# A change to a kernel

A Trainium2 kernel in raw Bass for eight cores. Each change is traced through the code before it is run; then its result is given, and at the end why.

## The inputs

The reference program's inputs, by name, type and shape, before any split over the cores:

~~~text
L0_attn_x: float32 [4, 4096, 1024]
L0_attn_Wd: float32 [1024, 1024]
L0_attn_bd: float32 [1024]
L0_attn_Wi: float32 [1024, 1024]
L0_attn_bi: float32 [1024]
L0_attn_gamma: float32 [1024]
L0_attn_beta: float32 [1024]
L0_ffn_router_w: float32 [1024, 8]
L0_ffn_w1: float32 [8, 1024, 4096]
L0_ffn_b1: float32 [8, 4096]
L0_ffn_w2: float32 [8, 4096, 1024]
L0_ffn_b2: float32 [8, 1024]
L0_ffn_gamma: float32 [8, 1024]
L0_ffn_beta: float32 [8, 1024]
~~~

## The kernel

This version passes the check below. Parts that the changes do not touch are left out, as marked.

~~~python
import numpy as np
from contextlib import ExitStack
import concourse.bass as bass
import concourse.mybir as mybir
from concourse.bass import IndirectOffsetOnAxis
from concourse.bass_utils import run_bass_kernel_spmd
F32 = mybir.dt.float32
BF16 = mybir.dt.bfloat16
I32 = mybir.dt.int32
U32 = mybir.dt.uint32
AF = mybir.ActivationFunctionType
ALU = mybir.AluOpType
AX = mybir.AxisListType
D = 1024
FC = 8
FF = 4096
E = 8
T_ALL = 4096
T_OWN = 2048
ST = 512
NT = T_ALL // ST
OWN0 = NT // 2
NU = T_ALL // 128
NV = T_OWN // 128
U0 = NU - NV
BLK = 128
NB = (2 * T_OWN + E * (BLK - 1)) // BLK
NCH = 4
CH = 8192
NCA = 3
NXR = 6
NID = 8
XB = 6
IDW = 16
BIG = 1 << 20
SEED = float(0x5F3759DF - 0x400000 - 0x80000000)
EPS1 = 1e-5
EPS2 = 1e-6
MAXB = T_OWN // BLK
C_IOTA, C_THR = 0, 8
C_JJ = C_THR + MAXB - 1
C_JV = C_JJ + NB
C_DP = C_JV + NB
C_WC = C_DP + 1
C_TOK = C_WC + NCH
C_P = C_TOK + NV
C_N = C_P + 1
def constants():
    p = np.arange(128, dtype=np.float32)[:, None]
    c = np.zeros((128, C_N), dtype=np.float32)
    c[:, C_IOTA:C_THR] = np.arange(E)
    c[:, C_THR:C_JJ] = BLK * np.arange(1, MAXB)
    c[:, C_JJ:C_JV] = np.arange(NB)
    c[:, C_JV:C_DP] = BLK * np.arange(NB)
    c[:, C_DP:C_WC] = p + T_OWN
    c[:, C_WC:C_TOK] = p + 128 * np.arange(NCH)
    c[:, C_TOK:C_P] = p + 128 * np.arange(NV)
    c[:, C_P:] = p
    return c
def build_nc():
    nc = bass.Bass("TRN2", target_bir_lowering=False)
    def din(name, shape):
        return nc.dram_tensor(name, shape, F32, kind="ExternalInput").ap()
# ... lines 64 to 70 left out
    rw = din("rw", [128, FC * E])
    w1t = din("w1t", [E * NCH * 128, CH])
    w2t = din("w2t", [E * NCH * 128, CH])
    b1t = din("b1t", [128, 32 * E])
    rowt = din("rowt", [E, 3 * D])
    out = nc.dram_tensor("out", [T_OWN + BLK, D], F32, kind="ExternalOutput").ap()
    xn2d = nc.dram_tensor("xn2_scr", [T_OWN + 128, D], BF16, kind="Internal").ap()
    ids = nc.dram_tensor("ids_scr", [E * T_OWN, IDW], F32, kind="Internal").ap()
# ... lines 79 to 83 left out
    def sem(name):
        return stack.enter_context(nc.semaphore(name))
    def sems(name, n):
        return [sem(f"{name}{i}") for i in range(n)]
    def sb(name, shape, dt, scope=stack):
        return scope.enter_context(nc.sbuf_tensor(name, shape, dt))
# ... lines 90 to 93 left out
    idl, xgl, b1l, rowl, yadd = sems("idl", NID), sems("xgl", NXR), sem("b1l"), sem("rowl"), sem("yadd")
    w1l, w2l = sems("w1l", NCH), sems("w2l", NCH)
    xtt, dimm, stt_, rtt, rtr, rnk, cntm = (
        sem("xtt"), sem("dimm"), sem("stt_"), sem("rtt"), sem("rtr"), sem("rnk"), sem("cntm"))
    tT, w1m, w2m = sem("tT"), sem("w1m"), sem("w2m")
    xnd, xte, diev, xxd, xn2, rte, gsg, gel = (
        sem("xnd"), sem("xte"), sem("diev"), sem("xxd"), sem("xn2"), sem("rte"), sem("gsg"), sem("gel"))
# ... lines 101 to 104 left out
    xTe, psv, yv, b1s = sem("xTe"), sem("psv"), sem("yv"), sem("b1s")
    bta = sems("bta", 2)
    zer, p_seq, rsd, st2, idc = sem("zer"), sem("p_seq"), sem("rsd"), sem("st2"), sem("idc")
# ... lines 108 to 118 left out
    mv_s = [sb(f"mv_s{i}", [128, 2], F32) for i in range(2)]
    mv_m = [sb(f"mv_m{i}", [128, 2], F32) for i in range(2)]
    rss = [sb(f"rss{i}", [128, 1], F32) for i in range(2)]
# ... lines 122 to 149 left out
    idxf = sb("idxf", [128, NB], F32)
    idxx = sb("idxx", [128, NB], I32)
    idxrow = sb("idxrow", [128, NB], I32)
    chg = sb("chg", [128, NB], F32)
    wbase = sb("wbase", [128, NB], F32)
    idxw = sb("idxw", [128, NB * NCH], I32)
    idsb = sb("idsb", [128, NB * 2], F32)
    idxt = sb("idxt", [128, NB], I32)
    idxo = sb("idxo", [128, NB], I32)
    bst2 = sb("bst2", [128, 12], F32)
    mv2 = sb("mv2", [128, 2], F32)
    rs2 = sb("rs2", [128, 1], F32)
    v_h = sb("v_h", [128, 1], F32)
    v_t = sb("v_t", [128, 1], F32)
    w1a = sb("w1a", [128, NCA * CH], BF16)
    pall = stack.enter_context(nc.psum_tensor("pall", [128, 4096], F32))
    def bank(i, n=1):
        return pall[:, i * 512:(i + n) * 512]
    ssm = ExitStack()
    wdi_b = sb("wdi_b", [128, 2 * FC * D], BF16, ssm)
# ... lines 170 to 182 left out
    ones_b = sb("ones_b", [128, 128], BF16, ssm)
    rs1 = sb("rs1", [128, NU], F32, ssm)
    nm1 = sb("nm1", [128, NU], F32, ssm)
    rp1 = sb("rp1", [128, NV], F32, ssm)
    st2c = sb("st2c", [128, 2 * NV], F32, ssm)
    tg = sb("tg", [128, NV * 2 * IDW], F32, ssm)
    bd_c = sb("bd_c", [128, FC], F32, ssm)
    bi_c = sb("bi_c", [128, FC], F32, ssm)
    ssm.close()
    ffn = ExitStack()
    w1b = sb("w1b", [128, (NCH - NCA) * CH], BF16, ffn)
    w2sb = sb("w2sb", [128, NCH * CH], BF16, ffn)
    hT = [sb(f"hT_{i}", [128, 32 * BLK], BF16, ffn) for i in range(2)]
    oh = sb("oh", [128, NB * E], F32, ffn)
    b1a = sb("b1a", [128, 32 * E], F32, ffn)
    b1x = sb("b1x", [128, 32 * E], F32, ffn)
    xrow = [sb(f"xrow_{i}", [128, D], BF16, ffn) for i in range(NXR)]
    xT = [sb(f"xT_{i}", [128, FC * BLK], BF16, ffn) for i in range(2)]
    b1c = [sb(f"b1c_{i}", [128, 32], F32, ffn) for i in range(2)]
    tb = [sb(f"tb_{i}", [128, D], F32, ffn) for i in range(2)]
    rowc = sb("rowc", [128, 3 * D], F32, ffn)
    def tokens_psum(v):
        return bank(4 + 2 * (v % 2), 2).rearrange("p (b f) -> p b f", f=512)
    def w1_chunk(c):
        return w1a[:, c * CH:(c + 1) * CH] if c < NCA else w1b[:, (c - NCA) * CH:(c - NCA + 1) * CH]
    def id_of(j):
        return idsb[:, 2 * j:2 * j + 2]
    def up_psum(i):
        return pall[:, (i % 3) * 512:(i % 3) * 512 + BLK]
    with nc.Block() as block:
        @block.sync
        def _(y):
            def load_x(u):
                if u >= XB:
                    y.wait_ge(xnd, u - XB + 1)
                y.dma_start(x1[u % XB][:], ssm_x[u * 128:(u + 1) * 128, :]).then_inc(xl[u % XB], 16)
            def load_xp(v):
                if v >= 4:
                    y.wait_ge(xo[v % 4], 16 * (v // 4))
                    y.wait_ge(xn2, v - 3)
                u = U0 + v
                y.dma_start(xp[v % 4][:], ssm_x[u * 128:(u + 1) * 128, :]).then_inc(xp_ld[v % 4], 16)
            def store_mid(v):
                y.wait_ge(ymid, v + 1)
                y.dma_start(out[v * 128:(v + 1) * 128, :], xp[v % 4][:]).then_inc(xo[v % 4], 16)
            def store_xn2(v):
                y.wait_ge(xn2, v + 1)
                y.dma_start(xn2d[v * 128:(v + 1) * 128, :], xr[v % 3][:]).then_inc(xns[v % 3], 16)
            for u in range(6):
                load_x(u)
            y.wait_ge(zer, 1)
            y.dma_start(ids.rearrange("(p b a) w -> p b (a w)", p=128, b=4),
                        w1a[:, 0:1024].bitcast(F32).unsqueeze(1).to_broadcast([128, 4, 512])
                        ).then_inc(idz, 16)
            y.dma_start(xn2d[T_OWN:T_OWN + 128, :], w1a[:, 0:1024]).then_inc(idz, 16)
            for u in range(6, 10):
                load_x(u)
            for t in range(NU + 7):
                if t == 4:
                    y.wait_ge(gbl, 32)
                    y.dma_start(out[T_OWN:T_OWN + BLK, :], bet_r[:]).then_inc(dmp, 16)
                if t + 10 < NU:
                    load_x(t + 10)
                if 0 <= t - 22 < NV:
                    store_mid(t - 22)
                if 0 <= t - 19 < NV:
                    load_xp(t - 19)
                if 0 <= t - 23 < NV:
                    store_xn2(t - 23)
            y.wait_ge(stt_, NV)
            y.dma_start(b1a[:], b1t).then_inc(b1l, 16)
        @block.gpsimd
        def _(q):
            chain = [0]
            def then(ins):
                ins.then_inc(p_seq, 1)
                chain[0] += 1
                q.wait_ge(p_seq, chain[0])
            def root(of_mv, eps):
                then(q.tensor_scalar(p_h[:], of_mv[:, 1:2], eps, 0.5, ALU.add, ALU.mult))
                then(q.tensor_scalar(p_y[:].bitcast(I32), p_h[:].bitcast(I32), -0.5, SEED,
                                     ALU.mult, ALU.add))
                for i in range(3):
                    if i:
                        then(q.tensor_scalar(p_y[:], p_t[:], 1.5, p_y[:], ALU.subtract, ALU.mult))
                    then(q.tensor_scalar(p_t[:], p_y[:], p_h[:], p_y[:], ALU.mult, ALU.mult))
            def root_of_states(v):
                q.wait_ge(mvs, v + 1)
                root(mv_s[v % 2], EPS1)
                q.tensor_scalar(rss[v % 2][:], p_t[:], 1.5, p_y[:], ALU.subtract, ALU.mult
                                ).then_inc(rsd, 1)
                q.wait_ge(rsd, v + 1)
            def norm_of_xmid(v):
                to = st2c[:, 2 * v:2 * v + 2]
                q.wait_ge(mvm, v + 1)
                root(mv_m[v % 2], EPS1)
                then(q.tensor_scalar(to[:, 0:1], p_t[:], 1.5, p_y[:], ALU.subtract, ALU.mult))
                q.tensor_scalar(to[:, 1:2], mv_m[v % 2][:, 0:1], -1.0, to[:, 0:1],
                                ALU.mult, ALU.mult).then_inc(st2, 1)
            def add_beta(v):
                if v == 0:
                    q.wait_ge(gbl, 32)
                q.wait_ge(xxd, v + 1)
                q.dma_start(xp[v % 4][:], bet_r[:], accum_op=ALU.add
                            ).then_inc(bta[v % 2], 16)
            pair_rows = q.to_reg(E * T_OWN * IDW // 2 - 1)
            slot_rows, own_rows = q.to_reg(E * T_OWN - 1), q.to_reg(T_OWN + 127)
            w_rows, row_rows, out_rows = (
                q.to_reg(E * NCH * 128 - 1), q.to_reg(E - 1), q.to_reg(T_OWN + BLK - 1))
            def scatter_ids(v):
                q.wait_ge(slv, v + 1)
                q.wait_ge(gsg, v + 1)
                for c in range(2):
                    q.indirect_dma_start(
                        ids, IndirectOffsetOnAxis(slot[:, 2 * v + c:2 * v + c + 1], 0),
                        tg[:, (2 * v + c) * IDW:(2 * v + c + 1) * IDW], None, bounds_check=slot_rows,
                        oob_is_err=False).then_inc(scat, 16)
# ... lines 300 to 313 left out
            q.tensor_scalar(slots, slots, cstf[:, C_P:C_N], float(T_OWN), ALU.add, ALU.add).then_inc(zer, 1)
            def first_w2(i):
                q.dma_start(w2sb[:, i * CH:(i + 1) * CH],
                            w2t[i * 128:(i + 1) * 128, :]
                            ).then_inc(w2p[i], 16)
            for t in range(NU + 10):
                if 2 <= t < 2 + 4 * NCA and t % 4 == 2:
                    c = t // 4
                    if c == 0:
                        q.wait_ge(idz, 32)
                    q.wait_ge(dimm, 4 * t)
                    q.dma_start(w1_chunk(c), w1t[c * 128:(c + 1) * 128, :]).then_inc(w1p, 16)
                if 0 <= t - 22 < NV:
                    norm_of_xmid(t - 22)
                if 0 <= t - 21 < NV:
                    root_of_states(t - 21)
                if 0 <= t - 20 < NV:
                    add_beta(t - 20)
                if 0 <= t - 26 < NV:
                    scatter_ids(t - 26)
                if t == NU + 3:
                    q.wait_ge(dimm, 16 * NT)
                    q.dma_start(w1b[:].rearrange("p (c f) -> p c f", c=NCH - NCA),
                                w1t[NCA * 128:NCH * 128, :].rearrange("(c p) f -> p c f", p=128)
                                ).then_inc(w1q, 16)
                    first_w2(0)
                    first_w2(1)
            q.wait_ge(zer, 3)
            def gather_ids(j):
                q.indirect_dma_start(id_of(j), None, pairs, IndirectOffsetOnAxis(idxx[:, j:j + 1], 0),
                                     bounds_check=pair_rows, oob_is_err=False).then_inc(idl[j % NID], 16)
            def gather_x(j):
                q.wait_ge(idl[j % NID], 16 * (j // NID + 1))
                q.tensor_copy(idxt[:, j:j + 1], id_of(j)[:, 1:2]).then_inc(idc, 1)
                q.wait_ge(idc, j + 1)
                if j >= NXR:
                    q.wait_ge(psv, j - NXR + 1)
                q.indirect_dma_start(xrow[j % NXR][:], None, xn2d, IndirectOffsetOnAxis(idxt[:, j:j + 1], 0),
                                     bounds_check=own_rows, oob_is_err=False).then_inc(xgl[j % NXR], 16)
            def gather_rows(j):
                q.indirect_dma_start(rowc[:], None, rowt,
                                     IndirectOffsetOnAxis(idxrow[:, j:j + 1], 0),
                                     bounds_check=row_rows, oob_is_err=False).then_inc(rowl, 16)
            def add_out(j):
                then(q.tensor_scalar(idxo[:, j:j + 1], id_of(j)[:, 1:2], fil[:, j:j + 1],
                                     dump[:, j:j + 1], ALU.mult, ALU.add))
                q.wait_ge(yv, j + 1)
                if j > 0:
                    q.wait_ge(yadd, 16 * j)
                q.indirect_dma_start(out, IndirectOffsetOnAxis(idxo[:, j:j + 1], 0),
                                     tb[j % 2][:], None, bounds_check=out_rows,
                                     compute_op=ALU.add).then_inc(yadd, 16)
            def gather_w(dst, table, signal, j, c):
                at = j * NCH + c
                q.indirect_dma_start(dst, None, table, IndirectOffsetOnAxis(idxw[:, at:at + 1], 0),
                                     bounds_check=w_rows, oob_is_err=False).then_inc(signal, 16)
            def next_w1(i, c):
                if i + 1 < NB:
                    q.wait_ge(w1m, 32 * i + 8 * c + 8)
                    gather_w(w1_chunk(c), w1t, w1l[c], i + 1, c)
            def next_w2(i, c):
                if 1 <= i < NB:
                    q.wait_ge(w2m, NCH * (i - 1) + c + 1)
                    gather_w(w2sb[:, c * CH:(c + 1) * CH], w2t, w2l[c], i, c)
            q.wait_ge(scat, 32 * NV)
            q.wait_ge(tbx, 1)
            for j in range(3):
                gather_ids(j)
            for i in range(4):
                q.wait_ge(xo[i], 16 * (NV // 4))
            for i in range(3):
                q.wait_ge(xns[i], 16 * ((NV - i + 2) // 3))
            q.wait_ge(dmp, 16)
            gather_x(0)
            gather_x(1)
            first_w2(2)
            first_w2(3)
            gather_x(2)
            for j in range(3, NID):
                gather_ids(j)
            q.wait_ge(tbw, 1)
            for i in range(NB + 2):
                for c in range(NCH):
                    next_w1(i, c)
                    if c == 0:
                        if i + 3 < NB:
                            gather_x(i + 3)
                        if i + NID < NB:
                            gather_ids(i + NID)
                    next_w2(i, c)
                    if c == 1:
                        if i >= 2:
                            add_out(i - 2)
                        if 1 <= i <= NB:
                            gather_rows(i - 1)
            q.wait_ge(yadd, 16 * NB)
        @block.tensor
        def _(t):
            def transpose_x(u):
                t.wait_ge(xnd, u + 1)
                if u > 0:
                    t.wait_ge(xte, u)
                if u >= 28:
                    t.wait_ge(rte, u - 27)
                to = bank(0).bitcast(BF16)
                for kk in range(FC):
                    ins = t.transpose(to[:, kk * 128:(kk + 1) * 128],
                                      xn[u % 2][:, kk * 128:(kk + 1) * 128], ident_b[:])
                ins.then_inc(xtt, 1)
            def products(k, m):
                if k == 0:
                    t.wait_ge(wdi[m], 16)
                for which in range(2):
                    i = 16 * k + 2 * m + which
                    if i >= 2:
                        t.wait_ge(diev, i - 1)
                    for kk in range(FC):
                        at = ((m * 2 + which) * FC + kk) * 128
                        ins = t.matmul(bank(1 + i % 2), wdi_b[:, at:at + 128],
                                       xnT[k % 2][:, kk * ST:(kk + 1) * ST],
                                       start=(kk == 0), stop=(kk == FC - 1))
                    ins.then_inc(dimm, 1)
            def transpose_states(v):
                k, s = OWN0 + v // 4, v % 4
                t.wait_ge(scn, 8 * (k + 1))
                if v >= 2:
                    t.wait_ge(ymid, v - 1)
                to = tokens_psum(v)
                for m in range(FC):
                    at = m * ST + s * 128
                    ins = t.transpose(to[:, m // 4, m % 4 * 128:(m % 4 + 1) * 128],
                                      states[k % 2][:, at:at + 128], ident_f[:])
                ins.then_inc(stt_, 1)
            def transpose_xn2(v):
                t.wait_ge(xn2, v + 1)
                t.wait_ge(xte, min(v + 28, NU))
                if v > 0:
                    t.wait_ge(rte, v)
                to = bank(0).bitcast(BF16)
                for kk in range(FC):
                    ins = t.transpose(to[:, kk * 128:(kk + 1) * 128],
                                      xr[v % 3][:, kk * 128:(kk + 1) * 128], ident_b[:])
                ins.then_inc(rtt, 1)
            def route(v):
                t.wait_ge(rte, v + 1)
                for kk in range(FC):
                    ins = t.matmul(pall[:, 3 * 512:3 * 512 + E], xn2T[v % 2][:, kk * 128:(kk + 1) * 128],
                                   rw_b[:, kk * E:(kk + 1) * E], start=(kk == 0), stop=(kk == FC - 1))
                ins.then_inc(rtr, 1)
            def rank(v):
                t.wait_ge(mvv, v + 1)
                if v > 0:
                    t.wait_ge(slv, v)
                to = pall[:, 3 * 512 + 64:3 * 512 + 64 + E]
                ins = t.matmul(to, lower_b[:], mb[v % 2][:], start=True, stop=(v == 0))
                if v > 0:
                    ins = t.matmul(to, ones_b[:], cum[:], start=False, stop=True)
                ins.then_inc(rnk, 1)
            t.wait_ge(idb, 16)
            for u in range(4):
                transpose_x(u)
            for step in range(NU + 9):
                k, s = step // 4, step % 4
                if step < NU:
                    if s == 0:
                        t.wait_ge(xte, 4 * (k + 1))
# ... lines 480 to 490 left out
                if 0 <= step - 23 < NV:
                    transpose_xn2(step - 23)
                if step < NU:
                    products(k, 2 * s + 1)
                if 0 < step < 3:
                    transpose_x(2 * step + 3)
                elif 3 <= step and step + 5 < NU:
                    transpose_x(step + 5)
                if 0 <= step - 20 < NV:
                    transpose_states(step - 20)
            t.wait_ge(slv, NV)
            t.matmul(pall[:, 3 * 512 + 128:3 * 512 + 128 + E], ones_b[:], cum[:],
                     start=True, stop=True).then_inc(cntm, 1)
            def transpose_block(j):
                t.wait_ge(xgl[j % NXR], 16 * (j // NXR + 1))
                if j > 0:
                    t.wait_ge(xTe, j)
                to = bank(3).bitcast(BF16)
                for kk in range(FC):
                    ins = t.transpose(to[:, kk * BLK:(kk + 1) * BLK],
                                      xrow[j % NXR][:, kk * 128:(kk + 1) * 128], ident_b[:])
                ins.then_inc(tT, 1)
            def up(j, c):
                if c == 0:
                    t.wait_ge(xTe, j + 1)
                if j > 0:
                    t.wait_ge(w1l[c], 16 * j)
                elif c == 0:
                    t.wait_ge(w1p, 16 * NCA)
                elif c == NCA:
                    t.wait_ge(w1q, 16)
                w = w1_chunk(c)
                for m in range(8):
                    i = 32 * j + 8 * c + m
                    if i >= 3:
                        t.wait_ge(gel, i - 2)
                    for kk in range(FC):
                        at = (m * FC + kk) * 128
                        ins = t.matmul(up_psum(i), w[:, at:at + 128],
                                       xT[j % 2][:, kk * BLK:(kk + 1) * BLK],
                                       start=(kk == 0), stop=(kk == FC - 1))
                    ins.then_inc(w1m, 1)
            def down(j, c):
                t.wait_ge(gel, 32 * j + 8 * c + 8)
                if c == 0 and j >= 2:
                    t.wait_ge(psv, j - 1)
                if j > 0:
                    t.wait_ge(w2l[c], 16 * j)
                else:
                    t.wait_ge(w2p[c], 16)
                for kk in range(8 * c, 8 * c + 8):
                    for dh in range(2):
                        at = kk * D + dh * 512
                        ins = t.matmul(bank(4 + 2 * (j % 2) + dh), hT[j % 2][:, kk * BLK:(kk + 1) * BLK],
                                       w2sb[:, at:at + 512], start=(kk == 0), stop=(kk == 31))
                ins.then_inc(w2m, 1)
            transpose_block(0)
            for i in range(NB + 1):
                for c in range(NCH):
                    if i < NB:
                        up(i, c)
                    if i > 0:
                        down(i - 1, c)
                    if c == 2 and i + 1 < NB:
                        transpose_block(i + 1)
        @block.scalar
        def _(s):
            s.dma_start(bd_c[:], bd).then_inc(cst, 16)
            s.dma_start(bi_c[:], bi).then_inc(cst, 16)
            s.dma_start(sel_c[:], sel).then_inc(cst, 16)
            s.dma_start(ident_f[:], ident_dram).then_inc(cst, 16)
            s.dma_start(cstf[:], cst_dram).then_inc(cst, 16)
            s.dma_start(gam_r[:], agam[0].partition_broadcast(128)).then_inc(gbl, 16)
            s.dma_start(bet_r[:], abet[0].partition_broadcast(128)).then_inc(gbl, 16)
            s.wait_ge(v_init, 1)
            s.activation(warm[:], ones8[:, 0:1], AF.Sigmoid)
            def norm_x(u):
                s.wait_ge(sts, u // 4 + 1)
                if u >= 2:
                    s.wait_ge(xtt, u - 1)
                s.activation(xn[u % 2][:], x1[u % XB][:], AF.Identity, bias=nm1[:, u:u + 1],
                             scale=rs1[:, u:u + 1]).then_inc(xnd, 1)
            def keep_xT(u):
                k, sub = u // 4, u % 4
                s.wait_ge(xtt, u + 1)
                if k >= 2:
                    s.wait_ge(dimm, 16 * (k - 1))
                s.activation(
                    xnT[k % 2][:].rearrange("p (kk t) -> p kk t", kk=FC)[:, :, sub * 128:(sub + 1) * 128],
                    bank(0).bitcast(BF16).rearrange("p (kk t) -> p kk t", kk=FC), AF.Copy
                ).then_inc(xte, 1)
            def gate(k, m):
                n = 8 * k + m
                s.wait_ge(dimm, 2 * n + 1)
                if n >= 2:
                    s.wait_ge(scn, n - 1)
                s.activation(dec[n % 2][:], bank(1), AF.Sigmoid, bias=bd_c[:, m:m + 1]
                             ).then_inc(diev, 1)
            def injected(k, m):
                n = 8 * k + m
                s.wait_ge(dimm, 2 * n + 2)
                s.activation(inj[n % 2][:], bank(2), AF.Identity, bias=bi_c[:, m:m + 1]
                             ).then_inc(diev, 1)
            def skip_x(v):
                u = U0 + v
                s.wait_ge(xp_ld[v % 4], 16 * (v // 4 + 1))
                s.activation(xp[v % 4][:], xp[v % 4][:], AF.Identity, bias=nm1[:, u:u + 1],
                             scale=rp1[:, v:v + 1]).then_inc(xxd, 1)
            def norm_xmid(v):
                s.wait_ge(st2, v + 1)
                if v >= 3:
                    s.wait_ge(xns[v % 3], 16 * (v // 3))
                    s.wait_ge(rtt, v - 2)
                s.activation(xr[v % 3][:], xp[v % 4][:], AF.Identity,
                             bias=st2c[:, 2 * v + 1:2 * v + 2], scale=st2c[:, 2 * v:2 * v + 1]
                             ).then_inc(xn2, 1)
            def keep_xn2T(v):
                s.wait_ge(rtt, v + 1)
                if v >= 2:
                    s.wait_ge(rtr, v - 1)
                s.activation(xn2T[v % 2][:], bank(0).bitcast(BF16), AF.Copy).then_inc(rte, 1)
            def gates(v):
                if v == 0:
                    s.wait_ge(v_init, 2)
                s.wait_ge(dv, v + 1)
                s.activation(tg[:, 2 * v * IDW:2 * v * IDW + 1], dgap[:, v:v + 1], AF.Sigmoid)
                s.activation(tg[:, (2 * v + 1) * IDW:(2 * v + 1) * IDW + 1], dgap[:, v:v + 1], AF.Sigmoid, scale=-1.0
                             ).then_inc(gsg, 1)
# ... lines 619 to 623 left out
            s.wait_ge(cst, 80)
            for step in range(NU + 9):
                k, sub = step // 4, step % 4
                if step == 2:
                    keep_xT(5)
                elif 2 < step and step + 4 < NU:
                    keep_xT(step + 4)
                if step < NU:
                    gate(k, 2 * sub)
                if 0 <= step - 20 < NV:
                    skip_x(step - 20)
                if step < NU:
                    injected(k, 2 * sub)
                if 0 < step < 3:
                    norm_x(2 * step + 2)
                    keep_xT(2 * step + 2)
                    norm_x(2 * step + 3)
                elif 3 <= step and step + 5 < NU:
                    norm_x(step + 5)
                if 0 <= step - 23 < NV:
                    keep_xn2T(step - 23)
                if step < NU:
                    gate(k, 2 * sub + 1)
                if 0 <= step - 25 < NV:
                    gates(step - 25)
                if step < NU:
                    injected(k, 2 * sub + 1)
                if 0 <= step - 22 < NV:
                    norm_xmid(step - 22)
            s.activation(warm[:], ones8[:, 0:1], AF.Gelu)
            for i in range(NB):
                s.wait_ge(b1s, i + 1)
                if i >= 2:
                    s.wait_ge(w2m, NCH * (i - 1))
                for m in range(32):
                    s.wait_ge(w1m, 32 * i + m + 1)
                    s.activation(hT[i % 2][:, m * BLK:(m + 1) * BLK], up_psum(32 * i + m), AF.Gelu,
                                 bias=b1c[i % 2][:, m:m + 1]).then_inc(gel, 1)
        @block.vector
        def _(v_):
            done = [None]
            count = {}
            def ends(ins, of=v_seq):
                count[of] = count.get(of, 0) + 1
                ins.then_inc(of, 1)
                done[0] = (of, count[of])
            def after():
                v_.wait_ge(*done[0])
            def moments(src, of_bst, to, signal=v_seq):
                after()
                ends(v_.bn_stats(of_bst[:, 0:6], src[:, 0:512]))
                ends(v_.bn_stats(of_bst[:, 6:12], src[:, 512:1024]))
                after()
                ends(v_.bn_aggr(to, of_bst[:]), signal)
            def moments_of_x(u):
                s = u % 4
                v_.wait_ge(xl[u % XB], 16 * (u // XB + 1))
                moments(x1[u % XB], bst, mv_x[:, 2 * s:2 * s + 2])
            def norms_of_x(g):
                m_ = mv_x[:].rearrange("p (s w) -> p s w", w=2)
                rs, nm = rs1[:, 4 * g:4 * g + 4], nm1[:, 4 * g:4 * g + 4]
                after()
                ends(v_.tensor_scalar(n_h[:], m_[:, :, 1], EPS1, 0.5, ALU.add, ALU.mult))
                after()
                ends(v_.tensor_scalar(n_y[:].bitcast(I32), n_h[:].bitcast(I32), -0.5, SEED,
                                      ALU.mult, ALU.add))
                for i in range(3):
# ... lines 691 to 694 left out
                    after()
                    ends(v_.scalar_tensor_tensor(n_y[:] if i < 2 else rs, n_t[:], 1.5, n_y[:],
                                                 ALU.subtract, ALU.mult))
                after()
                if 4 * g >= U0:
                    ends(v_.tensor_scalar(rp1[:, 4 * g - U0:4 * g - U0 + 4], rs, 1.0, None, ALU.add))
                ends(v_.scalar_tensor_tensor(nm, m_[:, :, 0], -1.0, rs, ALU.mult, ALU.mult), sts)
            def scan(k, m):
                n = 8 * k + m
                if k == OWN0 and m == 0:
                    v_.wait_ge(cst, 80)
                    after()
                    ends(v_.tensor_scalar(carry[:], states[(k - 1) % 2][:, ST - 1::ST], sel_c[:, 0:1],
                                          None, ALU.mult))
                    after()
                if m == 0 and k >= OWN0 + 2:
                    v_.wait_ge(stt_, 4 * (k - OWN0 - 1))
                v_.wait_ge(diev, 2 * n + 2)
                if k == 0:
                    first = 0.0
                elif k == OWN0:
                    first = carry[:, m:m + 1]
                else:
                    first = states[(k - 1) % 2][:, m * ST + ST - 1:m * ST + ST]
                ends(v_.tensor_tensor_scan(states[k % 2][:, m * ST:(m + 1) * ST], dec[n % 2][:],
                                           inj[n % 2][:], first, ALU.mult, ALU.add), scn)
            def moments_of_states(v):
                v_.wait_ge(stt_, v + 1)
                src = tokens_psum(v)
                after()
                ends(v_.bn_stats(bst[:, 0:6], src[:, 0]))
                ends(v_.bn_stats(bst[:, 6:12], src[:, 1]))
                after()
                ends(v_.bn_aggr(mv_s[v % 2][:], bst[:]), mvs)
            def mid(v):
                x = xp[v % 4]
                st = tokens_psum(v)
                def pair(a):
                    return a[:].rearrange("p (b f) -> p b f", b=2)
                after()
                ends(v_.scalar_tensor_tensor(st, st, mv_s[v % 2][:, 0:1], pair(gam_r),
                                             ALU.subtract, ALU.mult))
                v_.wait_ge(bta[v % 2], 16 * (v // 2 + 1))
                v_.wait_ge(rsd, v + 1)
                after()
                ends(v_.scalar_tensor_tensor(pair(x), st, rss[v % 2][:], pair(x), ALU.mult, ALU.add),
                     ymid)
                if v >= 2:
                    v_.wait_ge(st2, v - 1)
                moments(x, bst, mv_m[v % 2][:], mvm)
            def choose(v):
                m_ = m12[v % 2][:].rearrange("p (c e) -> p c e", c=2)
                two = ixf[:, 2 * v:2 * v + 2]
                v_.wait_ge(rtr, v + 1)
                ends(v_.tensor_copy(lg[:], pall[:, 3 * 512:3 * 512 + E]), lgv)
                after()
                ends(v_.max(mx[:], lg[:]))
# ... lines 752 to 754 left out
                ends(v_.tensor_copy(two, ix[:, 0:2]))
                ends(v_.tensor_tensor(dgap[:, v:v + 1], mx[:, 0:1], mx[:, 1:2], ALU.subtract), dv)
                after()
                ends(v_.tensor_tensor(m_, cstf[:, C_IOTA:C_IOTA + E].unsqueeze(1).to_broadcast([128, 2, E]),
# ... lines 759 to 761 left out
            def place(v):
# ... lines 763 to 766 left out
                ends(v_.tensor_tensor(
                    r_, pall[:, 3 * 512 + 64:3 * 512 + 64 + E].unsqueeze(1).to_broadcast([128, 2, E]), m_,
                    ALU.mult))
                after()
                ends(v_.tensor_reduce(rsum[:], r_, AX.X, ALU.add))
                after()
                ends(v_.scalar_tensor_tensor(slot[:, 2 * v:2 * v + 2], ixf[:, 2 * v:2 * v + 2],
                                             float(T_OWN), rsum[:], ALU.mult, ALU.add), slv)
            v_.memset(ones_b[:], 1.0)
            v_.memset(ones8[:], 1.0)
            ends(v_.memset(cum[:], 0.0), v_init)
            for u in range(4):
                moments_of_x(u)
            norms_of_x(0)
            for step in range(NU + 10):
                k, s = step // 4, step % 4
                if 0 <= step - 21 < NV:
                    moments_of_states(step - 21)
                if step < NU:
                    scan(k, 2 * s)
                if 0 < step < 3:
                    moments_of_x(2 * step + 6)
                    moments_of_x(2 * step + 7)
                elif 3 <= step and step + 9 < NU:
                    moments_of_x(step + 9)
                if 0 <= step - 24 < NV:
                    choose(step - 24)
                if 0 <= step - 25 < NV:
                    place(step - 25)
                if step < NU:
                    scan(k, 2 * s + 1)
                if 0 <= step - 21 < NV:
# ... lines 799 to 807 left out
                if step == 0:
                    for u in range(4, 8):
                        moments_of_x(u)
                    norms_of_x(1)
                if s == 2 and step + 9 < NU:
                    norms_of_x((step + 9) // 4)
            def by_block(a):
                return a.unsqueeze(1).to_broadcast([128, NB, E])
            def grid(a):
                return a.rearrange("p (j e) -> p j e", e=E)
            scr = hT[1][:].bitcast(F32)
            le, tj = (scr[:, i * NB * E:(i + 1) * NB * E] for i in range(2))
            cmpe = scr[:, 2 * NB * E:2 * NB * E + E * (MAXB - 1)]
            v_.wait_ge(cntm, 1)
            after()
            ends(v_.tensor_copy(cnt[:], pall[:, 3 * 512 + 128:3 * 512 + 128 + E]))
            after()
            ends(v_.tensor_tensor(cmpe.rearrange("p (e i) -> p e i", e=E),
# ... lines 826 to 846 left out
            ends(v_.tensor_tensor(grid(tj), grid(oh[:]), by_block(cnt[:]), ALU.mult))
            ends(v_.scalar_tensor_tensor(r0[:], exj[:], -float(BLK), cstf[:, C_JV:C_DP], ALU.mult, ALU.add))
            after()
            ends(v_.tensor_reduce(nj[:], grid(tj), AX.X, ALU.add))
            ends(v_.scalar_tensor_tensor(row0[:], ej[:], float(T_OWN), r0[:], ALU.mult, ALU.add))
            after()
            ends(v_.tensor_tensor(rem[:], nj[:], r0[:], ALU.subtract))
            ends(v_.tensor_scalar(idxf[:], row0[:], cstf[:, C_P:C_N], float(IDW // 2), ALU.add, ALU.mult))
            after()
            ends(v_.tensor_scalar(inv[:], rem[:], cstf[:, C_P:C_N], None, ALU.is_le))
            after()
            ends(v_.scalar_tensor_tensor(idxx[:], inv[:], float(BIG), idxf[:], ALU.mult, ALU.add), tbx)
            ends(v_.tensor_tensor(chg[:, 1:NB], ej[:, 1:NB], ej[:, 0:NB - 1], ALU.subtract))
            ends(v_.tensor_copy(idxrow[:, 0:1], ej[:, 0:1]))
            after()
# ... lines 862 to 865 left out
            ends(v_.tensor_scalar(dump[:], inv[:], cstf[:, C_DP:C_WC], None, ALU.mult))
            ends(v_.scalar_tensor_tensor(wbase[:, 1:NB], ej[:, 1:NB], float(NCH * 128), chg[:, 1:NB],
                                         ALU.mult, ALU.add))
            after()
            ends(v_.tensor_tensor(
                idxw[:].rearrange("p (j c) -> p j c", c=NCH)[:, 1:NB],
                wbase[:, 1:NB].unsqueeze(2).to_broadcast([128, NB - 1, NCH]),
                cstf[:, C_WC:C_TOK].unsqueeze(1).to_broadcast([128, NB - 1, NCH]), ALU.add), tbw)
            def bias_of(j):
                if j == 0:
                    v_.wait_ge(b1l, 16)
                if j >= 2:
                    v_.wait_ge(gel, 32 * (j - 1))
                after()
                ends(v_.tensor_tensor(b1x[:].rearrange("p (m e) -> p m e", e=E),
                                      b1a[:].rearrange("p (m e) -> p m e", e=E),
                                      oh[:, j * E:(j + 1) * E].unsqueeze(1).to_broadcast([128, 32, E]),
                                      ALU.mult))
                after()
                ends(v_.tensor_reduce(b1c[j % 2][:], b1x[:].rearrange("p (m e) -> p m e", e=E), AX.X,
                                      ALU.add), b1s)
            def keep_block(j):
                v_.wait_ge(tT, j + 1)
                if j >= 2:
                    v_.wait_ge(w1m, 32 * (j - 1))
                ends(v_.tensor_copy(xT[j % 2][:], bank(3).bitcast(BF16)), xTe)
            def residual(j):
                after()
                ends(v_.tensor_tensor(tb[j % 2][:], bank(4 + 2 * (j % 2), 2), rowc[:, 0:D], ALU.add))
                after()
                ends(v_.tensor_tensor(tb[j % 2][:], tb[j % 2][:], xrow[j % NXR][:], ALU.add), psv)
            def normalise(j):
                y = rs2[:]
                moments(tb[j % 2], bst2, mv2[:])
                after()
                ends(v_.tensor_scalar(v_h[:], mv2[:, 1:2], EPS2, 0.5, ALU.add, ALU.mult))
                ends(v_.scalar_tensor_tensor(tb[j % 2][:], tb[j % 2][:], mv2[:, 0:1], rowc[:, D:2 * D],
                                             ALU.subtract, ALU.mult))
                after()
                ends(v_.tensor_scalar(y.bitcast(I32), v_h[:].bitcast(I32), -0.5, SEED, ALU.mult, ALU.add))
                for _ in range(3):
                    after()
                    ends(v_.scalar_tensor_tensor(v_t[:], y, v_h[:], y, ALU.mult, ALU.mult))
                    after()
                    ends(v_.scalar_tensor_tensor(y, v_t[:], 1.5, y, ALU.subtract, ALU.mult))
                after()
                ends(v_.scalar_tensor_tensor(tb[j % 2][:], tb[j % 2][:], y, rowc[:, 2 * D:3 * D], ALU.mult, ALU.add))
                after()
                ends(v_.tensor_scalar(tb[j % 2][:], tb[j % 2][:], id_of(j)[:, 0:1], None, ALU.mult), yv)
            def finish(j):
                v_.wait_ge(w2m, NCH * (j + 1))
                v_.wait_ge(rowl, 16 * (j + 1))
                if j >= 2:
                    v_.wait_ge(yadd, 16 * (j - 1))
                residual(j)
                normalise(j)
            bias_of(0)
            keep_block(0)
            for i in range(NB + 2):
                if i >= 2:
                    finish(i - 2)
                if i + 1 < NB:
                    bias_of(i + 1)
                    keep_block(i + 1)
            after()
    ffn.close()
    stack.close()
    nc.finalize()
    return nc
_NC_CACHE = [None]
def kernel(L0_attn_x, L0_attn_Wd, L0_attn_bd, L0_attn_Wi, L0_attn_bi,
           L0_attn_gamma, L0_attn_beta, L0_ffn_router_w, L0_ffn_w1, L0_ffn_b1,
           L0_ffn_w2, L0_ffn_b2, L0_ffn_gamma, L0_ffn_beta):
    def f32(a):
        return np.asarray(a, dtype=np.float32)
    def columns(a):
        return np.ascontiguousarray(f32(a).reshape(FC, 128).T)
    x = np.ascontiguousarray(f32(L0_attn_x))
    B, T, _ = x.shape
    wdi = np.stack([f32(L0_attn_Wd), f32(L0_attn_Wi)]).reshape(2, FC, 128, FC, 128).transpose(3, 2, 0, 1, 4)
    w1 = f32(L0_ffn_w1).reshape(E, FC, 128, NCH, 8, 128).transpose(0, 3, 2, 4, 1, 5)
    w2 = f32(L0_ffn_w2).reshape(E, NCH, 8, 128, D).transpose(0, 1, 3, 2, 4)
    common = {
        "WdWi": np.ascontiguousarray(wdi).reshape(FC * 128, 2 * D),
# ... lines 950 to 953 left out
        "rw": np.ascontiguousarray(
            f32(L0_ffn_router_w).reshape(FC, 128, E).transpose(1, 0, 2)).reshape(128, FC * E),
        "w1t": np.ascontiguousarray(w1).reshape(E * NCH * 128, CH),
        "w2t": np.ascontiguousarray(w2).reshape(E * NCH * 128, CH),
        "b1t": np.ascontiguousarray(f32(L0_ffn_b1).reshape(E, 32, 128).transpose(2, 1, 0)).reshape(128, 32 * E),
        "rowt": np.ascontiguousarray(
# ... lines 960 to 962 left out
    for c in range(8):
        b, h = c // 2, c % 2
        own = x[b, h * T_OWN:(h + 1) * T_OWN, :]
        prefix = x[b, 0:T_OWN, :] if h == 1 else own
        im = dict(common)
        im["ssm_x"] = np.ascontiguousarray(np.concatenate([prefix, own], axis=0))
        im["sel"] = np.full((128, 1), 1.0 if h == 1 else 0.0, dtype=np.float32)
        in_maps.append(im)
    if _NC_CACHE[0] is None:
# ... lines 972 to 978 left out
~~~

## The check

Each version is built for the chip and then run in the instruction-level simulator with its race detector on. The run must end, and the outputs must be finite and agree with the reference within bounds. A version can fail by a data race, a semaphore race, a deadlock, NaN or inf, wrong values, a read of memory that it has not written, or a refusal by the build. The simulator fills memory that was never written with NaN and refuses most reads of bytes that still belong to an earlier tile.

## Change 1, to the kernel above

~~~diff
--- before.py
+++ after.py
@@ -28,7 +28,8 @@
 NCH = 4
 CH = 8192
 NCA = 3
-NXR = 6
+VR = 10
+NXR = 7
 NID = 8
 XB = 6
 IDW = 16
@@ -192,7 +193,7 @@
     ffn = ExitStack()
     w1b = sb("w1b", [128, (NCH - NCA) * CH], BF16, ffn)
     w2sb = sb("w2sb", [128, NCH * CH], BF16, ffn)
-    hT = [sb(f"hT_{i}", [128, 32 * BLK], BF16, ffn) for i in range(2)]
+    hT = [sb(f"hT_{i}", [128, 32 * BLK], BF16, ffn) for i in range(3)]
     oh = sb("oh", [128, NB * E], F32, ffn)
     b1a = sb("b1a", [128, 32 * E], F32, ffn)
     b1x = sb("b1x", [128, 32 * E], F32, ffn)
@@ -208,7 +209,7 @@
     def id_of(j):
         return idsb[:, 2 * j:2 * j + 2]
     def up_psum(i):
-        return pall[:, (i % 3) * 512:(i % 3) * 512 + BLK]
+        return pall[:, (i % 3) * 512 + (i // 3 % 2) * BLK:(i % 3) * 512 + (i // 3 % 2 + 1) * BLK]
     with nc.Block() as block:
         @block.sync
         def _(y):
@@ -325,19 +326,17 @@
                     q.dma_start(w1_chunk(c), w1t[c * 128:(c + 1) * 128, :]).then_inc(w1p, 16)
                 if 0 <= t - 22 < NV:
                     norm_of_xmid(t - 22)
-                if 0 <= t - 21 < NV:
+                if 0 <= t - 21 < VR:
                     root_of_states(t - 21)
                 if 0 <= t - 20 < NV:
                     add_beta(t - 20)
                 if 0 <= t - 26 < NV:
                     scatter_ids(t - 26)
-                if t == NU + 3:
+                if t == NU + 1:
                     q.wait_ge(dimm, 16 * NT)
                     q.dma_start(w1b[:].rearrange("p (c f) -> p c f", c=NCH - NCA),
                                 w1t[NCA * 128:NCH * 128, :].rearrange("(c p) f -> p c f", p=128)
                                 ).then_inc(w1q, 16)
-                    first_w2(0)
-                    first_w2(1)
             q.wait_ge(zer, 3)
             def gather_ids(j):
                 q.indirect_dma_start(id_of(j), None, pairs, IndirectOffsetOnAxis(idxx[:, j:j + 1], 0),
@@ -372,9 +371,9 @@
                     q.wait_ge(w1m, 32 * i + 8 * c + 8)
                     gather_w(w1_chunk(c), w1t, w1l[c], i + 1, c)
             def next_w2(i, c):
-                if 1 <= i < NB:
-                    q.wait_ge(w2m, NCH * (i - 1) + c + 1)
-                    gather_w(w2sb[:, c * CH:(c + 1) * CH], w2t, w2l[c], i, c)
+                if 2 <= i <= NB:
+                    q.wait_ge(w2m, NCH * (i - 2) + c + 1)
+                    gather_w(w2sb[:, c * CH:(c + 1) * CH], w2t, w2l[c], i - 1, c)
             q.wait_ge(scat, 32 * NV)
             q.wait_ge(tbx, 1)
             for j in range(3):
@@ -386,13 +385,13 @@
             q.wait_ge(dmp, 16)
             gather_x(0)
             gather_x(1)
-            first_w2(2)
-            first_w2(3)
             gather_x(2)
+            for i in range(4):
+                first_w2(i)
             for j in range(3, NID):
                 gather_ids(j)
             q.wait_ge(tbw, 1)
-            for i in range(NB + 2):
+            for i in range(NB + 3):
                 for c in range(NCH):
                     next_w1(i, c)
                     if c == 0:
@@ -402,10 +401,10 @@
                             gather_ids(i + NID)
                     next_w2(i, c)
                     if c == 1:
-                        if i >= 2:
-                            add_out(i - 2)
-                        if 1 <= i <= NB:
-                            gather_rows(i - 1)
+                        if i >= 3:
+                            add_out(i - 3)
+                        if 2 <= i <= NB + 1:
+                            gather_rows(i - 2)
             q.wait_ge(yadd, 16 * NB)
         @block.tensor
         def _(t):
@@ -522,8 +521,8 @@
                 w = w1_chunk(c)
                 for m in range(8):
                     i = 32 * j + 8 * c + m
-                    if i >= 3:
-                        t.wait_ge(gel, i - 2)
+                    if i >= 6:
+                        t.wait_ge(gel, i - 5)
                     for kk in range(FC):
                         at = (m * FC + kk) * 128
                         ins = t.matmul(up_psum(i), w[:, at:at + 128],
@@ -541,16 +540,16 @@
                 for kk in range(8 * c, 8 * c + 8):
                     for dh in range(2):
                         at = kk * D + dh * 512
-                        ins = t.matmul(bank(4 + 2 * (j % 2) + dh), hT[j % 2][:, kk * BLK:(kk + 1) * BLK],
+                        ins = t.matmul(bank(4 + 2 * (j % 2) + dh), hT[j % 3][:, kk * BLK:(kk + 1) * BLK],
                                        w2sb[:, at:at + 512], start=(kk == 0), stop=(kk == 31))
                 ins.then_inc(w2m, 1)
             transpose_block(0)
-            for i in range(NB + 1):
+            for i in range(NB + 2):
                 for c in range(NCH):
                     if i < NB:
                         up(i, c)
-                    if i > 0:
-                        down(i - 1, c)
+                    if i >= 2:
+                        down(i - 2, c)
                     if c == 2 and i + 1 < NB:
                         transpose_block(i + 1)
         @block.scalar
@@ -653,11 +652,11 @@
             s.activation(warm[:], ones8[:, 0:1], AF.Gelu)
             for i in range(NB):
                 s.wait_ge(b1s, i + 1)
-                if i >= 2:
-                    s.wait_ge(w2m, NCH * (i - 1))
+                if i >= 3:
+                    s.wait_ge(w2m, NCH * (i - 2))
                 for m in range(32):
                     s.wait_ge(w1m, 32 * i + m + 1)
-                    s.activation(hT[i % 2][:, m * BLK:(m + 1) * BLK], up_psum(32 * i + m), AF.Gelu,
+                    s.activation(hT[i % 3][:, m * BLK:(m + 1) * BLK], up_psum(32 * i + m), AF.Gelu,
                                  bias=b1c[i % 2][:, m:m + 1]).then_inc(gel, 1)
         @block.vector
         def _(v_):
@@ -726,6 +725,18 @@
                 ends(v_.bn_stats(bst[:, 6:12], src[:, 1]))
                 after()
                 ends(v_.bn_aggr(mv_s[v % 2][:], bst[:]), mvs)
+            def root_of_states(v):
+                y = rs2[:]
+                after()
+                ends(v_.tensor_scalar(v_h[:], mv_s[v % 2][:, 1:2], EPS1, 0.5, ALU.add, ALU.mult))
+                after()
+                ends(v_.tensor_scalar(y.bitcast(I32), v_h[:].bitcast(I32), -0.5, SEED, ALU.mult, ALU.add))
+                for i in range(3):
+                    after()
+                    ends(v_.scalar_tensor_tensor(v_t[:], y, v_h[:], y, ALU.mult, ALU.mult))
+                    after()
+                    ends(v_.scalar_tensor_tensor(y if i < 2 else rss[v % 2][:], v_t[:], 1.5, y,
+                                                 ALU.subtract, ALU.mult))
             def mid(v):
                 x = xp[v % 4]
                 st = tokens_psum(v)
@@ -735,7 +746,8 @@
                 ends(v_.scalar_tensor_tensor(st, st, mv_s[v % 2][:, 0:1], pair(gam_r),
                                              ALU.subtract, ALU.mult))
                 v_.wait_ge(bta[v % 2], 16 * (v // 2 + 1))
-                v_.wait_ge(rsd, v + 1)
+                if v < VR:
+                    v_.wait_ge(rsd, v + 1)
                 after()
                 ends(v_.scalar_tensor_tensor(pair(x), st, rss[v % 2][:], pair(x), ALU.mult, ALU.add),
                      ymid)
@@ -782,6 +794,8 @@
                 k, s = step // 4, step % 4
                 if 0 <= step - 21 < NV:
                     moments_of_states(step - 21)
+                    if step - 21 >= VR:
+                        root_of_states(step - 21)
                 if step < NU:
                     scan(k, 2 * s)
                 if 0 < step < 3:
@@ -921,9 +935,9 @@
                 normalise(j)
             bias_of(0)
             keep_block(0)
-            for i in range(NB + 2):
-                if i >= 2:
-                    finish(i - 2)
+            for i in range(NB + 3):
+                if i >= 3:
+                    finish(i - 3)
                 if i + 1 < NB:
                     bias_of(i + 1)
                     keep_block(i + 1)
~~~

### Trace

1. The hunks in order.
 - Constants: `VR = 10` is new; `NXR` goes 6→7 (one more `xgl` semaphore, one more `xrow`).
 - `hT` goes from two buffers to three.
 - `up_psum(i)` uses bank `i % 3` and half `i // 3 % 2`.
 - GpSimd: `root_of_states` only for v < 10; the `w1b` load moves to t = 33; `first_w2(0..3)` are issued after `gather_x(2)`.
 - `next_w2`, `add_out`, `gather_rows` and the loop bound shift by one block.
 - Tensor: `up` waits `gel` >= i-5; `down(i - 2, c)` replaces `down(i - 1, c)`; `hT[j % 3]`.
 - Scalar: `hT[i % 3]`, with `w2m` >= 4(i-2).
 - Vector: its own `root_of_states` for v >= 10; the `rsd` wait only for v < VR; `finish(i - 3)`.

2. Vector root. It reads `mv_s[v % 2]` after `after()`, which waits on the `mvs` count set by `bn_aggr`. The scratch `rs2`, `v_h`, `v_t` is persistent, and its next user is `normalise`, on the same engine. Could GpSimd still be reading `mv_s[0]` when v = 10 overwrites it? The GpSimd reader is v = 8, and `mid(8)` waited `rsd` >= 9 first. For v = 11, `mid(9)` waited `rsd` >= 10. From v = 12 both parties are on Vector. `rss[0]` for v = 10 is written after `mid(8)` read it. No later wait asks for `rsd` above 10. Nothing is lost here.

3. `w1b` load at t = 33. It waits `dimm` >= 16*8 = 128, the last product, at tensor step 31. Can steps up to 31 need GpSimd work from t >= 33? Vector step 31 runs `moments_of_states(10)`, and a `mid(10)` would need `add_beta(10)`, issued at t = 30. No cycle appears. `w1b` covers the first 16384 bytes of the `ffn` scope, the first half of `wdi_b` (32768 bytes), which is dead once `dimm` is 128.

4. Space and aliasing. NB = 5112 // 128 = 39. The `ffn` scope is now w1b 16384 + w2sb 65536 + hT 24576 + oh 1248 + b1a and b1x 2048 + xrow 14336 + xT 4096 + b1c 256 + tb 8192 + rowc 12288 = 148960; with `w1a` 49152 this makes 198112. The SBUF page of the Trainium skill gives about 208 KiB usable per partition, leaving about 14,700 beside these for persistent buffers. Those printed are small, but lines 122 to 149 are left out, so the total cannot be formed. `oh` and `b1a` move up by 8192 bytes onto another part of the closed `ssm` scope, whose lines 170 to 182 are left out. The `b1a` load waits `stt_` >= 16, so whether its new bytes are dead then cannot be decided. `hT[0]` and `hT[1]` (so `scr`) do not move. `hT[2]` is first written at i = 2, after the first group of `up(2)`, whose weights GpSimd gathered after its `xo`, `xns` and `scat` waits.

5. `xrow` with seven slots. `gather_x(i + 3)` in GpSimd iteration i waits `psv` >= i-3, so `residual(i - 4)` is done, the last reader of that slot. For i = 10 it loads block 13 into slot 6 and needs `residual(6)`. That needs `w2m` 28 (`down(6)`, tensor iteration 8) and `rowl` 112 (`gather_rows(6)`, GpSimd iteration 8). Both are earlier.

6. Down pipeline and `w2sb`. `next_w2(i, c)` waits `w2m` >= 4(i-2)+c+1, the end of `down(i-2, c)`, then loads block i-1. Trip i = 2, c = 0: waits 1, loads block 1; `down(1, 0)` waits `w2l[0]` >= 16. Last trip i = 39: loads block 38, which `down(38)` uses in tensor iteration 40, the last of `range(NB + 2)`. Block 0 uses `w2p`, issued once per chunk. Counts agree.

7. `hT[i % 3]`. Scalar at i = 3 waits `w2m` >= 4: `down(0)` has read `hT[0]`, in tensor iteration 2. `up(3)` belongs to iteration 3, so there is no cycle. At i = 38 it waits 144, the end of `down(35)`, tensor iteration 37.

8. Output side. GpSimd iteration i runs `add_out(i - 3)`, waiting `yv` >= i-2, then `gather_rows(i - 2)`. `rowc` is replaced only after `finish(i - 3)` has ended. Iteration 41 does `add_out(38)`; `gather_rows` ends at i = 40 with block 38. Vector's last `finish` is 38, at i = 41. `finish(j)` waits `yadd` >= 16(j-1), satisfied by `add_out(j - 2)`. The cycle through `down(j)` waiting `psv` >= j-1 also closes: that is `residual(j - 2)`, whose down products ended two trips earlier.

9. `up_psum`. i = 0: bank 0, columns 0–127. i = 3: bank 0, columns 128–255. i = 6: bank 0, columns 0–127 again. Is the slot free of its old data? `t.wait_ge(gel, i - 5)` at i = 6 asks `gel` >= 1, so the activation of 0 has read columns 0–127. By bytes the reuse is ordered.
 Does `start=True` on one half spoil the other half's sum? The PSUM page of the Trainium skill says the flag clears written-bits, not data, over the whole bank. The sum for i-3 has ended before matmul i starts, because tensor matmuls complete in order. Values survive.

10. Is the access itself legal, with one bank holding two live groups? Scalar reads `up_psum(3)`, bank 0 columns 128–255, after `s.wait_ge(w1m, 4)`. Tensor writes `up_psum(6)`, bank 0 columns 0–127, after `gel` >= 1. Nothing ties matmul 6 to activation 3, whose end gives `gel` = 4. Scalar may be reading bank 0 on all 128 partitions while the matmul writes bank 0 on all 128. Earlier, at i = 3, Tensor has no `gel` wait at all, while Scalar may read group 0 from the same bank after `w1m` >= 1. The PSUM page says a TensorE write and a ScalarE read on one bank and quadrant at once raise a collision even at disjoint columns, and that software must order by bank.

11. Does some other wait order this pair? Within `up(0, 0)` the waits before m = 3 are `xTe` and `w1p`, both earlier than any Gelu. At m = 6 and m = 7 the `gel` waits are 1 and 2. `down` enters only at tensor iteration 2, and its `gel` wait covers older groups. The old line waited `gel` >= i-2, exactly the reader of group i-3 in the same bank; the new one leaves three activations outstanding, one in each bank. The exposure recurs within every chunk.

12. Is bank 3 a counterexample among visible code? `rank(v)` waits `mvv` and `slv`, and Vector runs `choose(v)` before `place(v - 1)`, so printed waits appear to serialise bank 3. Lines 480 to 490 and parts of `choose` and `place` are left out, so this is not settled there.

13. Weighing. The root, down, `hT`, `w2sb` and `xrow` changes close. The shifted `oh` and `b1a` aliasing stays open for lack of lines. The strongest fault is step 10: from `up(0)`, group 3 onward, Tensor writes a PSUM bank that Scalar may be reading, with no ordering between the two. Bytes and values would be right, so only a check by bank finds it, and the check counts bank conflicts as races. The forecast is a data race by PSUM bank conflict.

Verdict before the run: it fails with a data race (chance of passing: 30 in 100).

### Result

The version failed with a data race.

~~~text
PsumBankConflict: PSUM bank conflict (core 0): Activation READ(pall) and the earlier PE WRITE(pall) both use PSUM bank 0, partitions 0-31, and nothing orders them: the earlier instruction is PE instruction #1733 and engine Activation is only synchronized with PE instructions through #1712.
Prior Instruction I-3974 :  PE Matmult out=[dt.float32@pall_set+128:[[4096, 128], [1, 128]]] in=[dt.bfloat16@xT_0_set+512:[[1024, 128], [1, 128]], dt.bfloat16@w1a_set+3584:[[24576, 128], [1, 128]]] start_tensor_calc=False stop_tensor_calc=False tile_size=(128, 128) tile_position=(0, 0) 
Current Instruction I-19288 : ACT Activation out=[dt.bfloat16@hT_0_set:[[4096, 128], [1, 128]]] in=[dt.float32@pall_set:[[4096, 128], [1, 128]], dt.float32@b1c_0_set:[[32, 128], [1, 1]], 1, 0] func=ActivationFunctionType.Gelu  update:S[gel]++1
~~~

## Trying a fix

Step 10 found it: the Matmult is group 3 (`pall_set+128`), the Activation READ is group 0 in bank 0, and `w1m` >= 1 covers PE only through #1712. A repair must order every write and read by bank; finishing consecutive groups in pairs keeps all six slots.

~~~diff
--- before.py
+++ after.py
@@ -210,5 +210,5 @@
         return idsb[:, 2 * j:2 * j + 2]
     def up_psum(i):
-        return pall[:, (i % 3) * 512 + (i // 3 % 2) * BLK:(i % 3) * 512 + (i // 3 % 2 + 1) * BLK]
+        return pall[:, (i // 2 % 3) * 512 + (i % 2) * BLK:(i // 2 % 3) * 512 + (i % 2 + 1) * BLK]
     with nc.Block() as block:
         @block.sync
@@ -522,6 +522,6 @@
                 for m in range(8):
                     i = 32 * j + 8 * c + m
-                    if i >= 6:
-                        t.wait_ge(gel, i - 5)
+                    if i >= 6 and i % 2 == 0:
+                        t.wait_ge(gel, i - 4)
                     for kk in range(FC):
                         at = (m * FC + kk) * 128
@@ -656,5 +656,5 @@
                     s.wait_ge(w2m, NCH * (i - 2))
                 for m in range(32):
-                    s.wait_ge(w1m, 32 * i + m + 1)
+                    s.wait_ge(w1m, 32 * i + m // 2 * 2 + 2)
                     s.activation(hT[i % 3][:, m * BLK:(m + 1) * BLK], up_psum(32 * i + m), AF.Gelu,
                                  bias=b1c[i % 2][:, m:m + 1]).then_inc(gel, 1)
~~~

Scalar now reads a bank only after both of its groups are written, and Tensor re-enters it at even i only after `gel` >= i-4, so both reads have ended. A chunk has eight groups, so no pair crosses a weight wait and no new cycle appears. Completed sums survive the second group's start flag. The remaining risk is a hidden fault in the shifted `oh`, `b1a` and `hT[2]` buffers, whose earlier occupants are left out; a pass is more likely. Chance of passing: 80 in 100.

The patched version passed the check.

The run confirms that pairing the groups orders bank 0 and the other two banks for the check; the patched version was not run on a chip. The patch cures the fault and keeps six slots. It gives up some overlap: the activation of an even group no longer runs beside the matmuls of the odd group after it. The shifted buffers passed with it, though no run tested those hunks alone.

## Why change 1 failed

The deciding rule is on the PSUM page of the Trainium skill and in the message: engines must be ordered by bank and quadrant, whatever the columns. Before the change, `gel` >= i-2 meant that the activation of group i-3, the last reader of that bank, had ended.

The PSUM page measures a TensorE write beside a ScalarE read in one bank and quadrant as a collision in which the reads mostly return wrong data, disjoint columns included. A chip would raise it, and could read wrong values, whenever the two overlap in time; this kernel was not run on one.

The trace in hindsight. Step 10 decided it, including the exact pair reported.

Step 11 is false in "leaves three activations outstanding, one in each bank". `gel` >= i-5 ends activations only through i-6, so five, i-5 to i-1, may be outstanding, and the conflicting one is i-3. The finding does not depend on it. Step 13's "Bytes and values would be right, so only a check by bank finds it" is false for a chip: the byte ranges are disjoint, but the PSUM page says that colliding reads mostly return wrong data and that the collision is reported as an error.

Step 4's doubts, the space total and the moved `oh` and `b1a`, are settled for the check, since the patched version keeps three `hT` and seven `xrow`. Step 2 ordered `mid` before later moments although the call of `mid` is in left-out lines; step 12 rested on left-out lines and said so.

To carry over. When a change packs two live accumulation groups into different columns of one PSUM bank and quadrant, order both directions by bank and quadrant. Recount the writer's reuse wait against the last reader there, from the first trips where the guard skips it, not against the reader of the same columns. Also check that a reader cannot start while the other group there is still being written: here that took the changed `w1m` wait as well as the `gel` wait.
